# A change to a kernel

A Trainium2 kernel in raw Bass. Each change is traced through the code before it is run; then its result is given, and at the end why.

## The inputs

From the reference program:

~~~python
kernel_name = 'mk_adj_preln_d1_adj_r2_1c3452'
~~~

The reference program's inputs, by name, type and shape:

~~~text
x: float32 [2048, 256]
adj: int32 [2048, 2048]
nodemask: int32 [2048]
L0_gnn_h_target: float32 [2048, 256]
L0_gnn_ln1_scale: float32 [256]
L0_gnn_ln1_bias: float32 [256]
L0_gnn_Wq: float32 [256, 256]
L0_gnn_bq: float32 [256]
L0_gnn_Wk: float32 [256, 256]
L0_gnn_bk: float32 [256]
L0_gnn_Wv: float32 [256, 256]
L0_gnn_bv: float32 [256]
L0_gnn_Wo: float32 [256, 256]
L0_gnn_bo: float32 [256]
L0_gnn_ln2_scale: float32 [256]
L0_gnn_ln2_bias: float32 [256]
L0_gnn_W1: float32 [256, 1024]
L0_gnn_W2: float32 [1024, 256]
~~~

## The kernel

This version passes the check below. Parts that the changes do not touch are left out, as marked.

~~~python
from contextlib import ExitStack
import concourse.bass as bass
from concourse import mybir
F32 = mybir.dt.float32
BF16 = mybir.dt.bfloat16
I32 = mybir.dt.int32
U32 = mybir.dt.uint32
ACT = mybir.ActivationFunctionType
ALU = mybir.AluOpType
AX_X = mybir.AxisListType.X
P = 128
HEADS = 8
HD = 32
EPS = 1e-5
MASKED = -(2.0 ** 100)
LIMIT = 2.0e17
CLAMP = 60.0
CHUNK = 512
TILES = CHUNK // P
RSQRT_GUESS = 0x5F3759DF
NEWTON = 3
WARM = 2
HALF = 2
SLOTS = 10
KEYS = 24
REST = KEYS - SLOTS
OFF, WHO, END = KEYS, KEYS + 1, KEYS + 2
RING = 3
PLACES = SLOTS + 1
EXPONENT = 0x7F800000
BIG = 2.0 ** 40
def graph_attention(nc, x, adj, nodemask, h_target, ln1_scale, ln1_bias, Wq, bq, Wk, bk, Wv, bv, Wo, bo,
                    ln2_scale, ln2_bias, W1, W2, out):
    S, D = x.shape
    FF = W1.shape[1]
    NCH = S // CHUNK
    ST = S // P
    NP = ST // 2
    DC = D // P
    FC = FF // P
    GROUPS = D // P
    PER = P // HD
    PAIRS = PER // 2
    QSCALE = float(HD) ** -0.5
    WIDE = D + HEADS
    FIRST_KEY = P * 127
    ROUNDS = ST + 5
# ... lines 48 to 51 left out
    kv_saved = nc.dram_tensor("kv_saved", [S, 2 * D], F32).ap()
    kv_rows = kv_saved.rearrange("(n p) d -> p n d", p=P)
    with ExitStack() as ctx:
        def sb(name, shape, dt, scope=ctx):
            return scope.enter_context(nc.sbuf_tensor(name, shape, dt))
        def sem(name):
            return ctx.enter_context(nc.semaphore(name))
        def psum(name):
            return ctx.enter_context(nc.psum_tensor(name, [P, 2, CHUNK], F32))
# ... lines 61 to 68 left out
        context_ps, attended_ps = turned[:, 0, 0:D], turned[:, 0, D:2 * D]
        VECTORS = (ln1_scale, ln1_bias, bo, ln2_scale, ln2_bias, bv)
        NV = DC * len(VECTORS) + ST
        ident = sb("ident", [P, P], F32)
        powers = sb("powers", [P, ST, P], BF16)
        before = sb("before", [P, P], F32)
# ... lines 75 to 87 left out
        rest_col = sb("rest_col", [P, DC], F32)
        warm = sb("warm", [P, ROUNDS], F32)
        stats = sb("stats", [P, TILES, 6], F32)
        moments = sb("moments", [P, ST, 2], F32)
        second = sb("second", [P, ST, 2], F32)
        second_t = sb("second_t", [P, ST, 2], F32)
        shift = sb("shift", [P, ST, 1], F32)
        spread = sb("spread", [P, ST, 1], F32)
        newton = sb("newton", [P, TILES, 1], F32)
        rstd = sb("rstd", [P, ST, 1], F32)
        shift_t = sb("shift_t", [P, ST, 1], F32)
        rstd_t = sb("rstd_t", [P, ST, 1], F32)
        stats_y = sb("stats_y", [P, 2, 6], F32)
        moments_y = sb("moments_y", [P, 2, 2, 2], F32)
        rstd_y = sb("rstd_y", [P, 2, 2, 1], F32)
        minus_half = sb("minus_half", [P, TILES], F32)
        shift_y = sb("shift_y", [P, 2, 2, 1], F32)
        bk_row = sb("bk_row", [P, D], F32)
        bq_row = sb("bq_row", [P, D], F32)
        wq = sb("wq", [P, DC, D], F32)
        wo = sb("wo", [P, DC, D], F32)
        w1 = sb("w1", [P, DC, FF], F32)
        w2 = sb("w2", [P, FC, D], F32)
        ht2 = sb("ht2", [P, DC, S], F32)
        q_rows = sb("q_rows", [P, ST, D], F32)
        sums_inverse = sb("sums_inverse", [P, ST, HEADS], F32)
# ... lines 114 to 133 left out
        top = sb("top", [P, 2, P], I32, main)
        left = sb("left", [P, 2, P], F32, main)
        owner = sb("owner", [P, 2, 2, P], F32, main)
        owner_from = sb("owner_from", [P, 2, P], F32, main)
        owner_T = sb("owner_T", [P, 2, 2, P], F32, main)
        with ExitStack() as late:
            near = sb("near", [P, RING, PLACES, 2 * D], F32, late)
            logits = sb("logits", [P, PLACES, HEADS], F32, late)
            values = sb("values", [P, PLACES, WIDE], F32, late)
            context = sb("context", [P, D], F32, late)
            context_T = sb("context_T", [P, DC, P], F32, late)
            y = sb("y", [P, TILES, D], F32, late)
            xr = sb("xr", [P, 2, 2, D], F32, late)
            with ExitStack() as last:
                yT = sb("yT", [P, 2, DC, 2 * P], F32, last)
                hidden = sb("hidden", [P, FC, 2 * P], F32, last)
                result = sb("result", [P, 2, 2, D], F32, last)
            with ExitStack() as targets:
                ht = sb("ht", [P, ST, D], F32, targets)
        with ExitStack() as early:
            xs = sb("xs", [P, ST, D], F32, early)
            hsT = sb("hsT", [P, 2, DC, CHUNK], F32, early)
            wkv = sb("wkv", [P, DC, 2 * D], F32, early)
            kv_out = sb("kv_out", [P, 2, TILES, 2 * D], F32, early)
        main.close()
# ... lines 159 to 235 left out
        summed_up = sem("summed_up")
        inverted = sem("inverted")
# ... lines 238 to 241 left out
        y_copied = sem("y_copied")
        measured = sem("measured")
        rooted_y = sem("rooted_y")
# ... lines 245 to 253 left out
        tested = sem("tested")
# ... lines 255 to 285 left out
        def rows_of(c):
            return slice(c * TILES, (c + 1) * TILES)
        def half_of(h):
            return slice(h * TILES // HALF, (h + 1) * TILES // HALF)
        def cols_of(c):
            return slice(c * CHUNK, (c + 1) * CHUNK)
        def pair_of(e):
            return slice(2 * e, 2 * e + 2)
        def row_vector(v):
            return v.rearrange("(o d) -> o d", o=1).to_broadcast([P, D])
        def query_bank(e):
            return e % 2 if e < NP - 2 else 1
        def load_flag(engine, name):
            engine.wait_ge(flag_made, 1)
            engine.sem_inc(gate[name], 1)
            return engine.value_load(flag[0:1, 0:1], min_val=0, max_val=1)
        CHUNK_STEPS = 2 * TILES + 2
        HALF_STEPS = 2 * TILES // HALF + 2
        TARGET_STEPS = 2 * TILES
        ROOTS_H = 3
        ROOTS_T = 4
        KV_STORES = (32, 48)
        LEVEL_STEPS = 10
        RANK_STEPS = 12
        SHARE_STEPS = 16
        SCORE_STEPS = 4
        MEASURE_STEPS = 2
        ROOT_STEPS = 4
        SLOW_MIX = 6 + 3 * NEWTON + 5
        def source_steps(c):
            return CHUNK_STEPS * (c - 1) + HALF * HALF_STEPS if c else 0
        def pair_in(n, first):
            e = (n - first) // 2
            return e if (n - first) % 2 == 0 and 0 <= e < NP else None
        def levelled_in(n):
            return pair_in(n, -4)
        def ranked_in(n):
            return pair_in(n, -3)
        def owned_in(n):
            return pair_in(n, -2)
        def shared_in(n):
            return pair_in(n, -1)
        def normed_in(n):
            return pair_in(n, 2)
        def widened_in(n):
            return pair_in(n, 3)
        def narrowed_in(n):
            return pair_in(n, 4)
        def finished_in(n):
            return pair_in(n, 6)
        FIRST_SQUARES = 5
        FIRST_ADJ = 5
# ... lines 338 to 399 left out
        def _(pool):
            def load_adj(m):
                if m >= TILES:
                    pool.wait_ge(worded, m // 2 - 1)
                pool.dma_start(adjacency[:, m % TILES, :], adj_rows[m]).then_inc(adj_in[m % TILES], 16)
            def roots_of(ts, signal, done, variance, mean, root, centre):
                nc.gpsimd.tensor_tensor(root[:, ts, :], variance, minus_half[:, 0:ts.stop - ts.start, None], ALU.pow
                                        ).then_inc(signal, 1)
                pool.wait_ge(signal, done + 1)
                nc.gpsimd.tensor_tensor(centre[:, ts, :], mean, root[:, ts, :], ALU.mult).then_inc(signal, 1)
                pool.wait_ge(signal, done + 2)
                nc.gpsimd.tensor_scalar(centre[:, ts, :], centre[:, ts, :], -1.0, None, ALU.mult).then_inc(signal, 1)
            def root_half(h):
                ts = half_of(h)
                pool.wait_ge(norm_h, HALF_STEPS * (h + 1))
                roots_of(ts, rooted_h, ROOTS_H * h, spread[:, ts, :], second[:, ts, 0:1], rstd, shift)
            def root_source(c):
                ts = rows_of(c)
                pool.wait_ge(norm_h, source_steps(c + 1))
                roots_of(ts, rooted_h, ROOTS_H * (HALF + c - 1), spread[:, ts, :], second[:, ts, 0:1], rstd, shift)
            def root_target(c):
                ts, done = rows_of(c), ROOTS_T * c
                pool.wait_ge(norm_t, TARGET_STEPS * (c + 1))
                nc.gpsimd.tensor_scalar(rstd_t[:, ts, :], second_t[:, ts, 1:2], EPS, None, ALU.add).then_inc(rooted_t, 1)
                pool.wait_ge(rooted_t, done + 1)
                roots_of(ts, rooted_t, done + 1, rstd_t[:, ts, :], second_t[:, ts, 0:1], rstd_t, shift_t)
            def root_pair(e):
                pool.wait_ge(measured, MEASURE_STEPS * 2 * (e + 1))
                if e >= 2:
                    pool.wait_ge(normed_y, 2 * (e - 1))
                nc.gpsimd.tensor_scalar(rstd_y[:, e % 2], moments_y[:, e % 2, :, 1:2], EPS, None, ALU.add
                                        ).then_inc(rooted_y, 1)
                pool.wait_ge(rooted_y, ROOT_STEPS * e + 1)
                nc.gpsimd.tensor_tensor(rstd_y[:, e % 2], rstd_y[:, e % 2], minus_half[:, 0:2, None], ALU.pow
                                        ).then_inc(rooted_y, 1)
                pool.wait_ge(rooted_y, ROOT_STEPS * e + 2)
                nc.gpsimd.tensor_tensor(shift_y[:, e % 2], moments_y[:, e % 2, :, 0:1], rstd_y[:, e % 2], ALU.mult
                                        ).then_inc(rooted_y, 1)
                pool.wait_ge(rooted_y, ROOT_STEPS * e + 3)
                nc.gpsimd.tensor_scalar(shift_y[:, e % 2], shift_y[:, e % 2], -1.0, None, ALU.mult
                                        ).then_inc(rooted_y, 1)
            nc.gpsimd.memset(ident[:], 0.0).then_inc(made, 1)
            pool.dma_start(vec_rows[NV - ST:NV, :], nodemask.rearrange("(n p) -> n p", p=P)).then_inc(nodes_in, 16)
            pool.wait_ge(made, 1)
            nc.gpsimd.affine_select(out=ident[:], in_=ident[:], compare_op=ALU.not_equal, fill=1.0, base=0,
                                    pattern=[[-1, P]], channel_multiplier=1).then_inc(made, 1)
            nc.gpsimd.memset(minus_half[:], -0.5).then_inc(made, 1)
            nc.gpsimd.memset(powers[:], 0.0).then_inc(made, 1)
            nc.gpsimd.memset(before[:], 1.0).then_inc(made, 1)
            nc.gpsimd.memset(upto[:], 1.0).then_inc(made, 1)
            nc.gpsimd.iota(count_int[:], [[1, P]], base=0, channel_multiplier=0).then_inc(counts_made, 1)
            nc.gpsimd.iota(lane_int[:, 0:1], [[1, 1]], base=0, channel_multiplier=1).then_inc(counts_made, 1)
            nc.gpsimd.iota(lane_int[:, 1:2], [[1, 1]], base=1, channel_multiplier=1).then_inc(counts_made, 1)
            pool.wait_ge(made, 6)
            nc.gpsimd.affine_select(out=before[:], in_=before[:], compare_op=ALU.is_ge, fill=0.0, base=-1,
# ... lines 455 to 478 left out
            def gather(n, slots):
                for s in slots:
                    if s == SLOTS:
                        pool.wait_ge(shared, SHARE_STEPS * (n // 2) + 13)
                        ids = far_index[:, n:n + 1]
                    else:
                        ids = index[:, n, s:s + 1]
                    pool.indirect_dma_start(
                        out=near[:, n % RING, s, :], out_offset=None, in_=kv_saved,
                        in_offset=bass.IndirectOffsetOnAxis(ap=ids.bitcast(U32), axis=0),
                        bounds_check=S - 1, oob_is_err=False
                    ).then_inc((far_in if s == SLOTS else near_in)[n % RING], 16)
            def free_ring(n):
                if n < RING:
                    for parity in range(2):
                        pool.wait_ge(kv_stored[parity], KV_STORES[parity])
                else:
                    pool.wait_ge(weighed, n - RING + 1)
                pool.wait_ge(indexed, 2 * (n // 2) + 2)
# ... lines 498 to 521 left out
        def _(act):
# ... lines 523 to 525 left out
            def rectify(ts):
                for t in ts:
                    nc.scalar.activation(xs[:, t, :], xs[:, t, :], ACT.Relu, bias=shift[:, t, :]
                                         ).then_inc(rectified, 1)
            def rectify_half(h):
                act.wait_ge(centred, h + 1)
                rectify(range(h * TILES // HALF, (h + 1) * TILES // HALF))
            def rectify_chunk(c):
                act.wait_ge(centred, HALF + c)
                rectify(range(c * TILES, (c + 1) * TILES))
            def normalise(ts):
                for t in ts:
                    nc.scalar.activation(xs[:, t, :], xs[:, t, :], ACT.Identity, bias=shift[:, t, :],
                                         scale=rstd[:, t, :]).then_inc(normed_h, 1)
            def normalise_half(h):
                act.wait_ge(rooted_h, ROOTS_H * (h + 1))
                normalise(range(h * TILES // HALF, (h + 1) * TILES // HALF))
            def normalise_source(c):
                act.wait_ge(rooted_h, ROOTS_H * (HALF + c))
                normalise(range(c * TILES, (c + 1) * TILES))
            def normalise_target(c):
                act.wait_ge(rooted_t, ROOTS_T * (c + 1))
                for t in range(c * TILES, (c + 1) * TILES):
                    nc.scalar.activation(ht[:, t, :], ht[:, t, :], ACT.Identity, bias=shift_t[:, t, :],
                                         scale=rstd_t[:, t, :]).then_inc(normed_t, 1)
            def source_affine(c):
                act.wait_ge(x_turned, c + 1)
                if c == 0:
                    act.wait_ge(columns_made, 1)
                if c >= 2:
                    act.wait_ge(kv_projected, TILES * (c - 1))
                for d in range(DC):
                    nc.scalar.activation(hsT[:, c % 2, d, :], wide[:, d, :], ACT.Identity, bias=beta1[:, d:d + 1],
                                         scale=gamma1[:, d:d + 1]).then_inc(x_affine, 1)
            def values_out(*ts):
                for n in ts:
                    c, t = n // TILES, n % TILES
                    if n == 0:
                        act.wait_ge(nodes_made, 1)
                    if c >= 2 and t == 0:
                        act.wait_ge(kv_stored[c % 2], 16)
                    act.wait_ge(kv_projected, n + 1)
                    nc.scalar.activation(kv_out[:, c % 2, t, D:2 * D], turned[:, n % 2, 0:D], ACT.Copy,
                                         scale=nodes[:, n:n + 1]).then_inc(v_out, 1)
            def target_affine(c):
                act.wait_ge(t_turned, c + 1)
                if c == 0:
                    act.wait_ge(rest_made, 2)
                for d in range(DC):
                    nc.scalar.activation(ht2[:, d, cols_of(c)], wide[:, d, :], ACT.Identity,
                                         bias=rest_col[:, d:d + 1], scale=gamma1[:, d:d + 1]).then_inc(t_affine, 1)
            def load_exp(at):
                nc.scalar.activation(warm[:, at:at + 1], ident[:, 0:1], ACT.Exp).then_inc(warmed, 1)
            def square(m):
                act.wait_ge(adj_in[m % TILES], 16 * (m // TILES + 1))
                nc.scalar.activation(adjacency[:, m % TILES, :], adjacency[:, m % TILES, :], ACT.Square,
                                     accum_out=squares[:, m:m + 1]).then_inc(squared, 1)
            def place_query(n):
                act.wait_ge(q_out, n // 2 + 1)
                if n:
                    act.wait_ge(scored, SCORE_STEPS * (n - 1) + 2)
                else:
                    act.wait_ge(k_out, ST)
                nc.scalar.copy(query_ps, q_rows[:, n, :]).then_inc(query_in, 1)
            act.wait_ge(made, 2)
            load_exp(0)
# ... lines 592 to 617 left out
            act.wait_ge(rows_in, 32)
            nc.scalar.mul(bq_row[:], bq_row[:], QSCALE).then_inc(q_scaled, 1)
            values_out(9)
            normalise_target(1)
            values_out(10)
            act.wait_ge(wq_in, 16)
            nc.scalar.mul(wq[:], wq[:], QSCALE).then_inc(q_scaled, 1)
            values_out(11)
            square(2)
# ... lines 627 to 638 left out
            def exponentials(n):
                act.wait_ge(scored, SCORE_STEPS * (n + 1))
                if n:
                    act.wait_ge(weighed, n)
                nc.scalar.activation(weights, logits[:].rearrange("p s h -> p (s h)"), ACT.Exp).then_inc(exped, 1)
            def weights_to_sum(n):
                if n:
                    act.wait_ge(summed_up, n)
                nc.scalar.activation(values[:, :, D:WIDE], logits[:], ACT.Exp).then_inc(exped, 1)
            def divide(n):
                act.wait_ge(inverted, n + 1)
                if n:
                    act.wait_ge(context_turned, n)
                for h in range(HEADS):
                    hs = slice(h * HD, (h + 1) * HD)
                    nc.scalar.activation(context[:, hs], acc[:, hs], ACT.Copy, scale=sums_inverse[:, n, h:h + 1]
                                         ).then_inc(divided, 1)
            def norm_pair(e):
                act.wait_ge(rooted_y, ROOT_STEPS * (e + 1))
                for t in range(2):
                    at = (2 * e + t) % TILES
                    nc.scalar.activation(y[:, at, :], y[:, at, :], ACT.Identity, bias=shift_y[:, e % 2, t, :],
                                         scale=rstd_y[:, e % 2, t, :]).then_inc(normed_y, 1)
            def affine_pair(e):
                act.wait_ge(y_turned, e + 1)
                if e >= 2:
                    act.wait_ge(narrowed, 2 * (e - 1))
                for d in range(DC):
                    nc.scalar.activation(yT[:, e % 2, d, :], turned[:, 0, d * 2 * P:(d + 1) * 2 * P], ACT.Identity,
                                         bias=beta2_col[:, d:d + 1], scale=gamma2_col[:, d:d + 1]
                                         ).then_inc(y_affine, 1)
            def gelu(e, parts):
                for f in parts:
                    act.wait_ge(widened, FC // 2 * e + f + 1)
                    if e and f == 0:
                        act.wait_ge(narrowed, 2 * e)
                    nc.scalar.activation(hidden[:, 2 * f:2 * f + 2, :],
                                         wide[:, f % 2, :].rearrange("p (f t) -> p f t", f=2), ACT.Gelu_apprx_tanh
                                         ).then_inc(gelu_out, 1)
            def copy_context(n):
                act.wait_ge(context_turned, n + 1)
                if n:
                    act.wait_ge(attended, n)
                nc.scalar.copy(context_T[:].rearrange("p d t -> p (d t)"), context_ps).then_inc(context_out, 1)
            def copy_y(n):
                act.wait_ge(attended, n + 1)
                if n >= TILES:
                    act.wait_ge(y_turned, n // 2 - 1)
                nc.scalar.copy(y[:, n % TILES, :], attended_ps).then_inc(y_copied, 1)
            for n in range(0, ROUNDS, 2):
                e = narrowed_in(n)
                if 0 < n <= ST:
                    divide(n - 1)
                if n + 1 < ST:
                    place_query(n + 1)
                if e is not None:
                    gelu(e, (2,))
                if 0 < n <= ST:
                    copy_context(n - 1)
                if e is not None:
                    gelu(e, (3,))
                    if n < ST:
                        load_exp(n)
                if n < ST:
                    exponentials(n)
                if n and n + FIRST_SQUARES < ST:
                    square(n + FIRST_SQUARES)
                if 0 < n <= ST:
                    copy_y(n - 1)
                if n < ST:
                    weights_to_sum(n)
                e = normed_in(n)
                if e is not None:
                    norm_pair(e)
                m = n + 1
                e = widened_in(m)
                if m + 1 < ST:
                    place_query(m + 1)
                if e is not None:
                    affine_pair(e)
                if m <= ST:
                    divide(m - 1)
                if m < ST:
                    exponentials(m)
                if m <= ST:
                    copy_context(m - 1)
                if m < ST:
                    weights_to_sum(m)
                if e is not None:
                    gelu(e, (0, 1))
                if m <= ST:
                    copy_y(m - 1)
                if m + FIRST_SQUARES < ST:
                    square(m + FIRST_SQUARES)
            general = load_flag(act, "act")
            with act.If(general):
                act.wait_ge(slow_loaded, 16 * 4)
                for g in range(GROUPS):
                    for half in range(2):
                        act.wait_ge(slow_k_turned, 2 * g + half + 1)
                        nc.scalar.copy(slow_kT[:, g, half * (S // 2):(half + 1) * (S // 2)],
                                       (wide if half == 0 else lines)[:].rearrange("p a t -> p (a t)")
                                       ).then_inc(slow_k_out, 1)
                act.sem_inc(slow_copied, 1)
                act.sem_inc(slow_out, 1)
                row = slow_logits[:].rearrange("p a s -> p (a s)")
                with act.Fori(0, ST) as j:
                    act.wait_ge(slow_q_turned, j + 1)
                    act.sem_inc(gate["act"], 1)
                    nc.scalar.copy(slow_qT[:].rearrange("p g t -> p (g t)"), small[:, 0, 0:D]).then_inc(slow_q_out, 1)
                    for h in range(HEADS):
                        act.wait_ge(slow_maxed, j * (2 * HEADS) + 2 * h + 2)
                        nc.scalar.activation(row, row, ACT.Exp, bias=slow_max[:, 1:2]).then_inc(slow_exped, 1)
                        act.wait_ge(slow_turned, j * HEADS + h + 2)
                        for b in range(2):
# ... lines 754 to 756 left out
                        if h % PER == PER - 1:
                            act.wait_ge(slow_done, j * HEADS + h + 1)
                            nc.scalar.copy(slow_context[:, h // PER, :], turned[:, 0, 0:P]).then_inc(slow_out, 1)
                    act.wait_ge(slow_y_turned, j + 1)
                    nc.scalar.copy(slow_yT[:].rearrange("p d t -> p (d t)"), small[:, 1, 0:DC * P]
# ... lines 762 to 768 left out
        def _(dve):
            def row_stats(src, t0, into, into0, signal, done, tiles=TILES):
                for t in range(tiles):
                    nc.vector.bn_stats(stats[:, t, :], src[:, t0 + t, :]).then_inc(signal, 1)
                dve.wait_ge(signal, done + tiles)
                for t in range(tiles):
                    nc.vector.bn_aggr(into[:, into0 + t, :], stats[:, t, :]).then_inc(signal, 1)
                dve.wait_ge(signal, done + 2 * tiles)
            def centre_rows(ts, done, tiles):
                row_stats(xs, ts.start, moments, ts.start, norm_x, done, tiles)
                nc.vector.tensor_scalar(shift[:, ts, :], moments[:, ts, 0:1], -1.0, None, ALU.mult
                                        ).then_inc(centred, 1)
            def centre_half(h):
                dve.wait_ge(x_in_half[h], 16)
                centre_rows(half_of(h), 2 * TILES // HALF * h, TILES // HALF)
            def centre(c):
                dve.wait_ge(x_in[c], 16)
                centre_rows(rows_of(c), 2 * TILES * c, TILES)
            def norm_rows(ts, base, tiles):
                dve.wait_ge(rectified, ts.stop)
                row_stats(xs, ts.start, second, ts.start, norm_h, base, tiles)
                nc.vector.tensor_scalar(spread[:, ts, :], moments[:, ts, 1:2], EPS, EPS * EPS, ALU.mult, ALU.add
                                        ).then_inc(norm_h, 1)
                dve.wait_ge(norm_h, base + 2 * tiles + 1)
                nc.vector.tensor_tensor(spread[:, ts, :], spread[:, ts, :], second[:, ts, 1:2], ALU.add
                                        ).then_inc(norm_h, 1)
            def norm_half(h):
                norm_rows(half_of(h), HALF_STEPS * h, TILES // HALF)
            def norm_source(c):
                norm_rows(rows_of(c), source_steps(c), TILES)
            def norm_target(c):
                dve.wait_ge(ht_in[c], 16)
                row_stats(ht, c * TILES, second_t, c * TILES, norm_t, TARGET_STEPS * c)
            def keys_out(c, ts):
                if c == 0:
                    dve.wait_ge(rows_in, 32)
                if c >= 2:
                    dve.wait_ge(kv_stored[c % 2], 16)
                for t in ts:
                    n = c * TILES + t
                    dve.wait_ge(kv_projected, n + 1)
                    nc.vector.scalar_tensor_tensor(out=kv_out[:, c % 2, t, 0:D], in0=lines[:, n % 2, 0:D],
                                                   scalar=nodes[:, n:n + 1], in1=bk_row[:], op0=ALU.mult, op1=ALU.add
                                                   ).then_inc(k_out, 1)
            def queries_out(e):
                dve.wait_ge(q_projected, e + 1)
                if e == 0:
                    dve.wait_ge(bias_made, 1)
                nc.vector.tensor_tensor(q_rows[:, pair_of(e), :],
                                        turned[:, query_bank(e), :].rearrange("p (t d) -> p t d", t=2),
                                        bq_row[:, None, :].to_broadcast([P, 2, D]), ALU.add).then_inc(q_out, 1)
            def make_rest():
                dve.wait_ge(rest_projected, 1)
                nc.vector.tensor_tensor(added_col[:], bo_col, small[:, 1, 0:DC], ALU.add).then_inc(rest_made, 1)
                dve.wait_ge(rest_made, 1)
                nc.vector.tensor_tensor(rest_col[:], added_col[:], beta1, ALU.add).then_inc(rest_made, 1)
            def make_bias():
                dve.wait_ge(bias_projected, 1)
                dve.wait_ge(q_scaled, 2)
                nc.vector.tensor_tensor(bq_row[:], bq_row[:], shifted, ALU.subtract).then_inc(bias_made, 1)
            def make_counts():
                dve.wait_ge(counts_made, 3)
                nc.vector.tensor_copy(count0[:], count_int[:]).then_inc(counts_made, 1)
                nc.vector.tensor_copy(lane[:], lane_int[:]).then_inc(counts_made, 1)
                nc.vector.tensor_scalar(place_bits[:], count_int[:], 16, None, ALU.logical_shift_left
                                        ).then_inc(counts_made, 1)
                dve.wait_ge(counts_made, 5)
                nc.vector.tensor_scalar(count1[:], count0[:], 1.0, None, ALU.add).then_inc(counts_made, 1)
                nc.vector.tensor_copy(sorted_keys[:, :, WHO:WHO + 1], lane[:, None, 1:2].to_broadcast([P, ST, 1])
                                      ).then_inc(counts_made, 1)
                dve.wait_ge(counts_made, 8)
# ... lines 840 to 855 left out
            def find_levels(e):
                for level in range(3):
                    find_level(e, level)
# ... lines 859 to 873 left out
            def make_index(e):
                ts = pair_of(e)
                nc.vector.tensor_scalar(index[:, ts, :], sorted_keys[:, ts, 0:KEYS].bitcast(I32), 16, None,
                                        ALU.logical_shift_right).then_inc(indexed, 1)
                nc.vector.tensor_scalar(bound[:, ts, 0:SLOTS], sorted_keys[:, ts, 0:SLOTS], BIG, -BIG / 2, ALU.mult, ALU.add
                                        ).then_inc(bounded, 1)
                dve.wait_ge(indexed, 2 * e + 1)
                first = e * 2 < RING
                nc.vector.tensor_scalar(index[:, ts, :], index[:, ts, :], -FIRST_KEY, 0 if first else None, ALU.add,
                                        *([ALU.max] if first else [])).then_inc(indexed, 1)
            def share_a(e):
                ts, done = pair_of(e), SHARE_STEPS * e
                nc.vector.tensor_scalar(far_valid_t[:], sorted_keys[:, ts, SLOTS:KEYS], 1.0, None, ALU.is_ge
                                        ).then_inc(shared, 1)
                dve.wait_ge(shared, done + 1)
                nc.vector.tensor_reduce(over[:, ts], far_valid_t[:], AX_X, ALU.add).then_inc(shared, 1)
            def take_offsets(e):
                dve.wait_ge(offset_made, e + 1)
                nc.vector.tensor_copy(sorted_keys[:, pair_of(e), OFF:END + 1:2], offsets_ps.rearrange("p k t -> p t k")
                                      ).then_inc(shared, 1)
# ... lines 894 to 907 left out
            def take_shared(e):
# ... lines 909 to 915 left out
                for t in range(2):
                    nc.vector.scalar_tensor_tensor(out=picked[:, t, :], in0=count0[:, 0:REST], scalar=far_rank[:, t:t + 1],
                                                   in1=moved[:, t, 0:REST], op0=ALU.is_equal, op1=ALU.mult,
                                                   accum_out=far_key[:, 2 * e + t:2 * e + t + 1]).then_inc(shared, 1)
                dve.wait_ge(shared, done + 11)
                nc.vector.tensor_scalar(far_index[:, ts], far_key[:, ts].bitcast(I32), 16, None, ALU.logical_shift_right
# ... lines 922 to 928 left out
            def own_sums(e):
                if e >= 2:
                    dve.wait_ge(summed_up, 2 * e - 2)
                for t in range(2):
                    nc.vector.tensor_scalar(owner_T[:, e % 2, t, :], count1[:], moved[:, t, REST + 1:REST + 2], None,
                                            ALU.is_equal).then_inc(shared, 1)
# ... lines 935 to 989 left out
            def score(n):
                dve.wait_ge(far_query_in, n + 1)
                dve.wait_ge(near_in[n % RING], 16 * SLOTS * (n // RING + 1))
                rows = near[:, n % RING, 0:SLOTS, 0:D]
                nc.vector.tensor_tensor(rows, rows,
                                        query_ps[:, None, :].to_broadcast([P, SLOTS, D]), ALU.mult).then_inc(scored, 1)
                dve.wait_ge(far_in[n % RING], 16 * (n // RING + 1))
                row = near[:, n % RING, SLOTS, 0:D]
                nc.vector.tensor_tensor(row, row, far_query, ALU.mult).then_inc(scored, 1)
            def sum_scores(n):
                done = SCORE_STEPS * n
                if n:
                    dve.wait_ge(exped, 2 * n)
                dve.wait_ge(scored, done + 2)
                nc.vector.tensor_reduce(logits[:],
                                        near[:, n % RING, :, 0:D].rearrange("p s (h i) -> p s h i", i=HD), AX_X, ALU.add
                                        ).then_inc(scored, 1)
            def clamp(n):
                done = SCORE_STEPS * n
                if n % 2 == 0:
                    dve.wait_ge(bounded, n // 2 + 1)
                    dve.wait_ge(shared, SHARE_STEPS * (n // 2) + 14)
                dve.wait_ge(scored, done + 3)
                nc.vector.scalar_tensor_tensor(out=logits[:], in0=logits[:], scalar=CLAMP,
                                               in1=bound[:, n, :, None].to_broadcast([P, PLACES, HEADS]),
                                               op0=ALU.min, op1=ALU.min).then_inc(scored, 1)
            def weigh(n):
                dve.wait_ge(exped, 2 * n + 1)
                if n:
                    dve.wait_ge(summed_up, n)
                nc.vector.tensor_tensor(values[:, :, 0:D].rearrange("p s (h i) -> p s h i", i=HD),
                                        near[:, n % RING, :, D:2 * D].rearrange("p s (h i) -> p s h i", i=HD),
                                        weights.rearrange("p (s h) -> p s h", h=HEADS)[:, :, :, None].to_broadcast(
                                            [P, PLACES, HEADS, HD]), ALU.mult).then_inc(weighed, 1)
            def invert(n):
                dve.wait_ge(summed_up, n + 1)
                nc.vector.reciprocal(sums_inverse[:, n, :], acc[:, D:WIDE]).then_inc(inverted, 1)
            def measure(n):
                e, t = n // 2, n % 2
                dve.wait_ge(y_copied, n + 1)
                nc.vector.bn_stats(stats_y[:, t, :], y[:, n % TILES, :]).then_inc(measured, 1)
                dve.wait_ge(measured, MEASURE_STEPS * n + 1)
                nc.vector.bn_aggr(moments_y[:, e % 2, t, :], stats_y[:, t, :]).then_inc(measured, 1)
            def finish(e):
                dve.wait_ge(x_again[e % 2], 16 * (e // 2 + 1))
                if e >= 2:
                    dve.wait_ge(stored[e % 2], 16 * (e // 2))
                for t in range(2):
                    n = 2 * e + t
                    dve.wait_ge(narrowed, 2 * e + 2)
                    nc.vector.scalar_tensor_tensor(out=result[:, e % 2, t, :], in0=turned[:, 1, t * D:(t + 1) * D],
                                                   scalar=nodes[:, n:n + 1], in1=xr[:, e % 2, t, :], op0=ALU.mult,
                                                   op1=ALU.add).then_inc(finished, 1)
            def test_ranges():
                every = near[:, 0, 0, 0:ST * KEYS].rearrange("p (n k) -> p n k", k=KEYS)
                nc.vector.tensor_scalar(every, sorted_keys[:, :, 0:KEYS], 1.0, None, ALU.is_ge).then_inc(tested, 1)
                nc.vector.tensor_scalar(bad[:, ST:2 * ST], sorted_keys[:, :, END], float(P), None, ALU.is_gt
                                        ).then_inc(tested, 1)
                nc.vector.tensor_scalar(bad[:, 2 * ST + 4:3 * ST + 4], sorted_keys[:, :, 0], 1.0, None, ALU.is_lt
                                        ).then_inc(tested, 1)
                inverses = sums_inverse[:].rearrange("p n h -> p (n h)")
                nc.vector.tensor_reduce(bad[:, 2 * ST:2 * ST + 1], inverses, AX_X, ALU.max).then_inc(tested, 1)
                nc.vector.tensor_reduce(bad[:, 2 * ST + 1:2 * ST + 2], inverses, AX_X, ALU.min).then_inc(tested, 1)
                dve.wait_ge(tested, 5)
                nc.vector.tensor_reduce(counted[:], every, AX_X, ALU.add).then_inc(tested, 1)
                nc.vector.tensor_scalar(bad[:, 2 * ST + 2:2 * ST + 3], bad[:, 2 * ST:2 * ST + 1], LIMIT, None, ALU.is_gt
                                        ).then_inc(tested, 1)
                nc.vector.tensor_scalar(bad[:, 2 * ST + 3:2 * ST + 4], bad[:, 2 * ST + 1:2 * ST + 2], 1.0 / LIMIT, None,
                                        ALU.is_lt).then_inc(tested, 1)
                dve.wait_ge(tested, 8)
                nc.vector.tensor_tensor(bad[:, 0:ST], counted[:], squares[:], ALU.not_equal).then_inc(tested, 1)
                nc.vector.tensor_copy(bad[:, 2 * ST:2 * ST + 2], bad[:, 2 * ST + 2:2 * ST + 4]).then_inc(tested, 1)
                dve.wait_ge(tested, 10)
                nc.vector.tensor_reduce(bad_all[:], bad[:], AX_X, ALU.max).then_inc(tested, 1)
            def make_flag():
                dve.wait_ge(bad_turned, 1)
                nc.vector.tensor_reduce(bad_one[:], small[0:1, 1, 0:P], AX_X, ALU.max).then_inc(tested, 1)
                dve.wait_ge(tested, 12)
                nc.vector.tensor_scalar(flag[:], bad_one[:], 0.0, None, ALU.is_gt).then_inc(flag_made, 1)
            for n in range(ROUNDS):
# ... lines 1070 to 1083 left out
                if n == 0:
                    queries_out(4)
                    queries_out(5)
                e = finished_in(n)
                if e is not None:
                    finish(e)
                if s is not None:
                    own_places(s)
                if c is not None:
                    own_sums(c)
                if n < ST:
                    weigh(n)
                e = normed_in(n)
                if e is not None:
                    measure(2 * e)
                    measure(2 * e + 1)
                e = levelled_in(n)
                if e is not None:
                    find_levels(e)
                e = ranked_in(n)
                if e is not None:
                    rank_keys(e)
                    make_index(e)
                    share_a(e)
                if n == 1:
                    queries_out(6)
                if n == 2:
                    queries_out(7)
# ... lines 1112 to 1116 left out
            with dve.If(general):
# ... lines 1118 to 1120 left out
                with dve.Fori(0, ST) as j:
# ... lines 1122 to 1127 left out
                    for h in range(HEADS):
# ... lines 1129 to 1131 left out
                        for b in range(2):
                            nc.vector.scalar_tensor_tensor(out=slow_logits[:, b], in0=slow_adj[:, b], scalar=MASKED,
                                                           in1=(wide, lines)[b][:].rearrange("p a t -> p (a t)"),
                                                           op0=ALU.mult, op1=ALU.add).then_inc(slow_masked, 1)
                        dve.wait_ge(slow_masked, j * (PAIRS * HEADS) + 2 * h + 3)
                        nc.vector.tensor_reduce(slow_max[:, 0:1], row, AX_X, ALU.max).then_inc(slow_maxed, 1)
# ... lines 1138 to 1140 left out
                        dve.wait_ge(slow_exped, n + 1)
                        nc.vector.tensor_reduce(slow_sum[:, 0:1], row, AX_X, ALU.add).then_inc(slow_scaled, 1)
                        dve.wait_ge(slow_scaled, j * (3 * HEADS) + 3 * h + 1)
                        nc.vector.reciprocal(slow_sum[:, 1:2], slow_sum[:, 0:1]).then_inc(slow_scaled, 1)
# ... lines 1145 to 1153 left out
                    dve.wait_ge(slow_mixed, base + 1)
                    nc.vector.bn_stats(stats[:, 0, :], y_).then_inc(slow_mixed, 1)
                    dve.wait_ge(slow_mixed, base + 2)
                    dve.sem_inc(gate["dve"], 1)
                    nc.vector.bn_aggr(second[:, 0, :], stats[:, 0, :]).then_inc(slow_mixed, 1)
                    dve.wait_ge(slow_mixed, base + 3)
                    nc.vector.tensor_scalar(sv, second[:, 0, 1:2], EPS, None, ALU.add).then_inc(slow_mixed, 1)
                    dve.wait_ge(slow_mixed, base + 4)
                    nc.vector.tensor_scalar(sr.bitcast(I32), sv.bitcast(I32), 1, None, ALU.arith_shift_right
# ... lines 1163 to 1167 left out
                    for k in range(NEWTON):
                        nc.vector.tensor_tensor(sn, sr, sr, ALU.mult).then_inc(slow_mixed, 1)
                        dve.wait_ge(slow_mixed, base + 7 + 3 * k)
                        nc.vector.scalar_tensor_tensor(out=sn, in0=sv, scalar=-0.5, in1=sn, op0=ALU.mult, op1=ALU.mult
# ... lines 1172 to 1178 left out
                    dve.wait_ge(slow_mixed, base + 7 + 3 * NEWTON)
                    nc.vector.tensor_tensor(y_, y_, slow_gamma[:], ALU.mult).then_inc(slow_mixed, 1)
                    dve.wait_ge(slow_mixed, base + 8 + 3 * NEWTON)
                    nc.vector.tensor_tensor(y_, y_, slow_beta[:], ALU.add).then_inc(slow_mixed, 1)
                    dve.wait_ge(slow_mixed, base + 9 + 3 * NEWTON)
                    nc.vector.tensor_scalar(y_, y_, nodes[:, bass.ds(j, 1)], None, ALU.mult).then_inc(slow_mixed, 1)
                    dve.wait_ge(slow_mixed, base + 10 + 3 * NEWTON)
                    dve.wait_ge(slow_stored, j * 16 + 16)
                    dve.sem_inc(gate["dve"], 1)
                    nc.vector.tensor_tensor(slow_result[:], y_, slow_x[:], ALU.add).then_inc(slow_mixed, 1)
                    dve.wait_ge(slow_mixed, base + 11 + 3 * NEWTON)
                    dve.wait_ge(slow_narrowed, j + 1)
# ... lines 1191 to 1193 left out
        def _(pe):
            def turn(dst, src, t0, signal, ready):
                for t in range(TILES):
                    pe.wait_ge(ready, t0 + t + 1)
                    for d in range(DC):
                        mm = pe.transpose(dst[:, d, t * P:(t + 1) * P], src[:, t0 + t, d * P:(d + 1) * P], ident[:])
                mm.then_inc(signal, 1)
            def turn_source(c):
                if c:
                    pe.wait_ge(x_affine, DC * c)
                turn(wide, xs, c * TILES, x_turned, normed_h)
            def turn_target(c):
                if c == 0:
                    pe.wait_ge(x_affine, DC * NCH)
                else:
                    pe.wait_ge(t_affine, DC * c)
                turn(wide, ht, c * TILES, t_turned, normed_t)
# ... lines 1211 to 1240 left out
            def project_bias():
                pe.wait_ge(q_scaled, 2)
                pe.wait_ge(rest_made, 2)
                for d in range(DC):
                    mm = pe.matmul(shifted, added_col[:, d:d + 1].to_broadcast([P, P]), wq[:, d, :],
                                   start=(d == 0), stop=(d == DC - 1))
                mm.then_inc(bias_projected, 1)
            def project_rest():
                pe.wait_ge(wo_in, 16)
                pe.wait_ge(columns_made, 1)
                for g in range(DC):
                    for d in range(DC):
                        mm = pe.matmul(small[:, 1, g:g + 1], wo[:, d, g * P:(g + 1) * P], bv_col[:, d:d + 1],
                                       start=(d == 0), stop=(d == DC - 1))
                mm.then_inc(rest_projected, 1)
            def put_in_words(e):
                pe.wait_ge(squared, 2 * e + 2)
                if e == 0:
                    pe.wait_ge(made, 8 + ST)
                else:
                    pe.wait_ge(levels, LEVEL_STEPS * (e - 1) + 3)
                at = 2 * e % TILES
                for b in range(ST):
                    mm = pe.matmul(words, powers[:, b, :], adjacency[:, at:at + 2, b * P:(b + 1) * P],
                                   start=(b == 0), stop=(b == ST - 1))
                mm.then_inc(worded, 1)
            def make_offsets(e):
                pe.wait_ge(shared, SHARE_STEPS * e + 2)
                if e == 0:
                    pe.wait_ge(made, 8)
                    pe.wait_ge(bias_made, 1)
                for k, triangle in enumerate((before, upto)):
                    mm = pe.matmul(offsets_ps[:, k, :], triangle[:], over[:, pair_of(e)], start=True, stop=True)
                mm.then_inc(offset_made, 1)
            def move_shared(e):
                pe.wait_ge(shared, SHARE_STEPS * e + 7)
                if e == 0:
                    pe.wait_ge(counts_made, 8)
                for t in range(2):
                    mm = pe.matmul(moved_ps[:, t, :], owner[:, e % 2, t, :], sorted_keys[:, 2 * e + t, SLOTS:WHO + 1],
                                   start=True, stop=True)
                mm.then_inc(moved_made, 1)
            def spread_query(n):
                pe.wait_ge(shared, SHARE_STEPS * (n // 2) + 6 + n % 2)
                pe.wait_ge(query_in, n + 1)
                pe.matmul(far_query, owner[:, n // 2 % 2, n % 2, :], q_rows[:, n, :], start=True, stop=True
                          ).then_inc(far_query_in, 1)
# ... lines 1288 to 1291 left out
            def warm_up(products_):
                for n in range(products_):
                    pe.matmul(turned[:, 1, :], ident[:], ident[:, None, :].to_broadcast([P, TILES, P]), start=True, stop=True)
# ... lines 1295 to 1327 left out
            def sum_up(n):
                pe.wait_ge(exped, 2 * (n + 1))
                pe.wait_ge(weighed, n + 1)
                if n:
                    pe.wait_ge(divided, HEADS * n)
                for s in range(SLOTS):
                    pe.matmul(acc, ident[:], values[:, s, :], start=(s == 0), stop=False)
                pe.wait_ge(shared, SHARE_STEPS * (n // 2) + 15 + n % 2)
                pe.matmul(acc, owner_T[:, n // 2 % 2, n % 2, :], values[:, SLOTS, :], start=False, stop=True
                          ).then_inc(summed_up, 1)
            def turn_context(n):
                pe.wait_ge(divided, HEADS * (n + 1))
                if n:
                    pe.wait_ge(y_copied, n)
                if normed_in(n) is not None:
                    pe.wait_ge(y_affine, DC * (normed_in(n) + 1))
                for d in range(DC):
                    mm = pe.transpose(context_ps[:, d * P:(d + 1) * P], context[:, d * P:(d + 1) * P], ident[:])
                mm.then_inc(context_turned, 1)
            def attend(n):
                pe.wait_ge(context_out, n + 1)
                for d in range(DC):
                    pe.matmul(attended_ps[:, d * P:(d + 1) * P], ht2[:, d, n * P:(n + 1) * P], ident[:],
                              start=(d == 0), stop=False)
                for d in range(DC):
                    mm = pe.matmul(attended_ps, context_T[:, d, :], wo[:, d, :], start=False, stop=(d == DC - 1))
                mm.then_inc(attended, 1)
            def turn_y(e):
                pe.wait_ge(normed_y, 2 * (e + 1))
                pe.wait_ge(y_copied, 2 * e + 2)
                for t in range(2):
                    at = (2 * e + t) % TILES
                    for d in range(DC):
                        mm = pe.transpose(turned[:, 0, d * 2 * P + t * P:d * 2 * P + (t + 1) * P],
                                          y[:, at, d * P:(d + 1) * P], ident[:])
                mm.then_inc(y_turned, 1)
# ... lines 1364 to 1505 left out
_INS = ['x', 'adj', 'nodemask', 'L0_gnn_h_target', 'L0_gnn_ln1_scale', 'L0_gnn_ln1_bias', 'L0_gnn_Wq', 'L0_gnn_bq',
        'L0_gnn_Wk', 'L0_gnn_bk', 'L0_gnn_Wv', 'L0_gnn_bv', 'L0_gnn_Wo', 'L0_gnn_bo', 'L0_gnn_ln2_scale',
        'L0_gnn_ln2_bias', 'L0_gnn_W1', 'L0_gnn_W2']
def kernel(**inputs):
# ... lines 1510 to 1515 left out
    for name in _INS:
        a = _np.ascontiguousarray(inputs[name])
        arrays[f"in_{name}"] = a
        args.append(nc.dram_tensor(f"in_{name}", a.shape, _mybir.dt.from_np(a.dtype), kind="ExternalInput").ap())
    shape = inputs['x'].shape
    args.append(nc.dram_tensor("out_0", shape, _mybir.dt.float32, kind="ExternalOutput").ap())
# ... lines 1522 to 1525 left out
~~~

## The check

Each version is built for the chip and then run in the instruction-level simulator with its race detector on. The run must end, and the outputs must be finite and agree with the reference within bounds. A version can fail by a data race, a semaphore race, a deadlock, NaN or inf, wrong values, a read of memory that it has not written, or a refusal by the build. The simulator fills memory that was never written with NaN and refuses most reads of bytes that still belong to an earlier tile.

## Change 1, to the kernel above

~~~diff
--- before.py
+++ after.py
@@ -97,7 +97,7 @@
         rstd = sb("rstd", [P, ST, 1], F32)
         shift_t = sb("shift_t", [P, ST, 1], F32)
         rstd_t = sb("rstd_t", [P, ST, 1], F32)
-        stats_y = sb("stats_y", [P, 2, 6], F32)
+        sum_y = sb("sum_y", [P, 2, 2, 1], F32)
         moments_y = sb("moments_y", [P, 2, 2, 2], F32)
         rstd_y = sb("rstd_y", [P, 2, 2, 1], F32)
         minus_half = sb("minus_half", [P, TILES], F32)
@@ -143,6 +143,7 @@
             context = sb("context", [P, D], F32, late)
             context_T = sb("context_T", [P, DC, P], F32, late)
             y = sb("y", [P, TILES, D], F32, late)
+            squared_y = sb("squared_y", [P, D], F32, late)
             xr = sb("xr", [P, 2, 2, D], F32, late)
             with ExitStack() as last:
                 yT = sb("yT", [P, 2, DC, 2 * P], F32, last)
@@ -310,7 +311,7 @@
         SHARE_STEPS = 16
         SCORE_STEPS = 4
         MEASURE_STEPS = 2
-        ROOT_STEPS = 4
+        ROOT_STEPS = 3
         SLOW_MIX = 6 + 3 * NEWTON + 5
         def source_steps(c):
             return CHUNK_STEPS * (c - 1) + HALF * HALF_STEPS if c else 0
@@ -427,16 +428,13 @@
                 pool.wait_ge(measured, MEASURE_STEPS * 2 * (e + 1))
                 if e >= 2:
                     pool.wait_ge(normed_y, 2 * (e - 1))
-                nc.gpsimd.tensor_scalar(rstd_y[:, e % 2], moments_y[:, e % 2, :, 1:2], EPS, None, ALU.add
+                nc.gpsimd.tensor_scalar(rstd_y[:, e % 2], moments_y[:, e % 2, :, 1:2], 1.0 / D, EPS, ALU.mult, ALU.add
                                         ).then_inc(rooted_y, 1)
                 pool.wait_ge(rooted_y, ROOT_STEPS * e + 1)
                 nc.gpsimd.tensor_tensor(rstd_y[:, e % 2], rstd_y[:, e % 2], minus_half[:, 0:2, None], ALU.pow
                                         ).then_inc(rooted_y, 1)
                 pool.wait_ge(rooted_y, ROOT_STEPS * e + 2)
                 nc.gpsimd.tensor_tensor(shift_y[:, e % 2], moments_y[:, e % 2, :, 0:1], rstd_y[:, e % 2], ALU.mult
-                                        ).then_inc(rooted_y, 1)
-                pool.wait_ge(rooted_y, ROOT_STEPS * e + 3)
-                nc.gpsimd.tensor_scalar(shift_y[:, e % 2], shift_y[:, e % 2], -1.0, None, ALU.mult
                                         ).then_inc(rooted_y, 1)
             nc.gpsimd.memset(ident[:], 0.0).then_inc(made, 1)
             pool.dma_start(vec_rows[NV - ST:NV, :], nodemask.rearrange("(n p) -> n p", p=P)).then_inc(nodes_in, 16)
@@ -684,7 +682,15 @@
                 act.wait_ge(attended, n + 1)
                 if n >= TILES:
                     act.wait_ge(y_turned, n // 2 - 1)
-                nc.scalar.copy(y[:, n % TILES, :], attended_ps).then_inc(y_copied, 1)
+                nc.scalar.activation(y[:, n % TILES, :], attended_ps, ACT.Copy, accum_out=sum_y[:, n // 2 % 2, n % 2, :]
+                                     ).then_inc(y_copied, 1)
+            def measure(n):
+                e, t = n // 2, n % 2
+                act.wait_ge(y_copied, n + 1)
+                nc.scalar.mul(moments_y[:, e % 2, t, 0:1], sum_y[:, e % 2, t, :], -1.0 / D).then_inc(measured, 1)
+                act.wait_ge(measured, MEASURE_STEPS * n + 1)
+                nc.scalar.activation(squared_y[:], y[:, n % TILES, :], ACT.Square, bias=moments_y[:, e % 2, t, 0:1],
+                                     accum_out=moments_y[:, e % 2, t, 1:2]).then_inc(measured, 1)
             for n in range(0, ROUNDS, 2):
                 e = narrowed_in(n)
                 if 0 < n <= ST:
@@ -707,6 +713,8 @@
                     copy_y(n - 1)
                 if n < ST:
                     weights_to_sum(n)
+                if 0 < n <= ST:
+                    measure(n - 1)
                 e = normed_in(n)
                 if e is not None:
                     norm_pair(e)
@@ -728,6 +736,7 @@
                     gelu(e, (0, 1))
                 if m <= ST:
                     copy_y(m - 1)
+                    measure(m - 1)
                 if m + FIRST_SQUARES < ST:
                     square(m + FIRST_SQUARES)
             general = load_flag(act, "act")
@@ -1024,12 +1033,6 @@
             def invert(n):
                 dve.wait_ge(summed_up, n + 1)
                 nc.vector.reciprocal(sums_inverse[:, n, :], acc[:, D:WIDE]).then_inc(inverted, 1)
-            def measure(n):
-                e, t = n // 2, n % 2
-                dve.wait_ge(y_copied, n + 1)
-                nc.vector.bn_stats(stats_y[:, t, :], y[:, n % TILES, :]).then_inc(measured, 1)
-                dve.wait_ge(measured, MEASURE_STEPS * n + 1)
-                nc.vector.bn_aggr(moments_y[:, e % 2, t, :], stats_y[:, t, :]).then_inc(measured, 1)
             def finish(e):
                 dve.wait_ge(x_again[e % 2], 16 * (e // 2 + 1))
                 if e >= 2:
@@ -1047,6 +1050,7 @@
                                         ).then_inc(tested, 1)
                 nc.vector.tensor_scalar(bad[:, 2 * ST + 4:3 * ST + 4], sorted_keys[:, :, 0], 1.0, None, ALU.is_lt
                                         ).then_inc(tested, 1)
+                dve.wait_ge(inverted, ST)
                 inverses = sums_inverse[:].rearrange("p n h -> p (n h)")
                 nc.vector.tensor_reduce(bad[:, 2 * ST:2 * ST + 1], inverses, AX_X, ALU.max).then_inc(tested, 1)
                 nc.vector.tensor_reduce(bad[:, 2 * ST + 1:2 * ST + 2], inverses, AX_X, ALU.min).then_inc(tested, 1)
@@ -1093,10 +1097,6 @@
                     own_sums(c)
                 if n < ST:
                     weigh(n)
-                e = normed_in(n)
-                if e is not None:
-                    measure(2 * e)
-                    measure(2 * e + 1)
                 e = levelled_in(n)
                 if e is not None:
                     find_levels(e)
~~~

### Trace

1. The diff, hunk by hunk.
 - `stats_y` goes, `sum_y` [P,2,2,1] comes.
 - `squared_y` [P,D] enters `late` between `y` and `xr`.
 - `ROOT_STEPS` goes from 4 to 3.
 - Pool `root_pair`: the first operation becomes `* 1/D + EPS`, and the closing negation with its wait goes.
 - ACT `copy_y` becomes an activation Copy with `accum_out=sum_y`; ACT gains `measure`, touching `y_copied`, `measured`, `moments_y` and `squared_y`.
 - ACT calls `measure(n - 1)` in even rounds before `norm_pair`, and `measure(m - 1)` in odd rounds after `copy_y`.
 - DVE loses `measure` and its two calls, and `test_ranges` gains `dve.wait_ge(inverted, ST)`.

2. Arithmetic. The new column 0 is `sum_y * (-1/D)`, which is minus the mean. Square computes (y + bias)^2, so column 1 is the sum of squared deviations. Pool forms column1/D + EPS, raises it to -0.5, and `shift_y` = (-mean) * rstd. That is the bias `norm_pair` needs, so dropping the multiplication by -1 is matched by the sign in `measure`. No other printed line reads `moments_y`.

3. Operands. Copy reads `attended_ps` in PSUM and writes fp32 SBUF. The accumulator output is [P,1] after the indices `n // 2 % 2, n % 2`. `square` already uses an accumulator output on ACT. The Square bias is a [P,1] fp32 SBUF pointer, which the Trainium skill's ScalarE page allows. The pool operation stays in SBUF. All shapes agree: `rstd_y[:, e % 2]` is [P,2,1], as is `moments_y[:, e % 2, :, 1:2]`.

4. Counts on `measured`. Sample n=0: the mul makes 1, the wait is 1, Square makes 2. n=1: wait 3, final 4. `root_pair(0)` waits for 2*2*1 = 4. n=7: wait 15, final 16, and `root_pair(3)` waits for 16. n=15: wait 31, final 32, and `root_pair(7)` waits for 32. Odd rounds m=1..15 give samples 0,2,..,14; even rounds n=2..16 give 1,3,..,15. Every sample is measured once, in order, by one engine.

5. Counts on `rooted_y`. Pair e waits for 3e+1 and 3e+2 and ends at 3e+3. `norm_pair(e)` waits for 3(e+1): 3 for e=0, 24 for e=7. Could pair 1's first increment mix with pair 0's last? `root_pair(1)` waits for `measured` 8. ACT reaches sample 2 at m=3, after `norm_pair(0)` at n=2 has waited for `rooted_y` 3. The increments are therefore ordered.

6. Does ACT now wait on itself through the pool? At n=2 the order is `copy_y(1)`, `weights_to_sum(2)`, `measure(1)`, `norm_pair(0)`. Sample 0 was measured at m=1, so `measured` reaches 4 by ACT's own increments, and only then does `norm_pair(0)` wait. At n=16, `measure(15)` precedes `norm_pair(7)`. The waits inside `measure` are on ACT's own earlier increments. Pool's round order is partly left out, but ACT already stood at this same wait on `rooted_y`. DVE's `weigh(n)`, which formerly preceded the measuring, needs `exped` 2n+1, and ACT issues that earlier in the round. No cycle is created.

7. Same-engine hazards on ACT. ACT program order is not trusted for read after write. The mul reads `sum_y` after `act.wait_ge(y_copied, n + 1)`, which the Copy's completion raises. Square reads the bias after `measured` 2n+1. `squared_y` is overwritten by sample n+1 only after `measured` 2n+3, which counts Square of sample n. `sum_y` slot (0,0), used by n=0 and n=4, was read by a mul already waited for.

8. Can `moments_y` be overwritten while Pool reads it? Pair 2 reuses slot 0; sample 4 is measured at m=5. ACT passed `norm_pair(0)` at n=2, which waited for all three root operations of pair 0. Samples 12 and 13 against pair 4 work the same way. For `y`, `norm_pair(e)` overwrites only after Pool saw `measured` 4(e+1), so both Squares have finished. The reuse of a `y` slot by `copy_y(4)` keeps its wait for `y_turned` 1, which comes after both normalisations of pair 0.

9. What did the removed `dve.wait_ge(y_copied, n + 1)` also order on DVE? `y_copied` 16 followed `divided`, which followed `inverted`, so it covered the reciprocal writes that `test_ranges` reduces. The new `dve.wait_ge(inverted, ST)` stands before both reductions of `inverses`: 16 increments from `invert(0..15)`. The call lines are left out. The test needs all 16 reciprocals, which places `invert(15)` ahead of it on the same queue.

10. `every` overwrites `near` slot 0, columns 0..383, and sample 15 uses slot 15 % 3 = 0, whose columns 256..511 are read by `weigh(15)`. This write comes before the new wait. `invert(15)` holds the queue until `summed_up` 16, and `sum_up(15)` waited for `weighed` 16, so the read has completed. The in-loop hazards on `logits`, `values` and `acc` have their own waits: `exped` 2n, `summed_up` n, and `divided` on PE. None leaned on `y_copied`.

11. Placement. With D=256 and ST=16, `near` takes 3*11*512*4 = 67584 bytes. The early tensors take 16384 + 8192 + 4096 + 16384 = 45056 and stay under `near`, so moving the later tensors by 1024 creates no overlap with them. `xr`, `yT`, `hidden`, `result` and `ht` move together, and the overlay of `ht` on the `last` group keeps its offsets. `squared_y` overlaps neither; it is write-only scratch. Growth is about 1 KiB. Several allocations are left out, so the total cannot be formed.

12. The general branch. DVE reaches it after `finish(7)`, which waits for `narrowed` 16, downstream of `norm_pair(7)` and so of the last write to `squared_y`. ACT itself gets there after its loop. Its `stats` and `second` buffers are untouched.

13. Weighing. No fault was reached. The riskiest new dependence is the read of `sums_inverse` in `test_ranges` without the old indirect fence; `dve.wait_ge(inverted, ST)` closes it. The ACT chain is closed by `act.wait_ge(measured, MEASURE_STEPS * n + 1)`. What remains is the unformed SBUF total and the hidden call lines. The forecast is that the version passes.

Verdict before the run: it passes the check (chance of passing: 88 in 100).

### Result

The version passed the check. It also gave the right result on a Trainium2 chip.

## Why change 1 passed

A near version failed with a data race:

~~~text
RaceCondition: Single-core race (core 0)
READ(sums_inverse) without proper synchronization with prior op WRITE(sums_inverse) which is DVE instruction #579, but this READ is only synchronized with DVE instructions through #578.
Prior Instruction I-2960 : DVE Reciprocal wait:S[summed_up]>=16 out=[dt.float32@sums_inverse_set+120:[[128, 128], [1, 8]]] in=[dt.float32@lines_set+768:[[1024, 128], [1, 8]]]  update:S[inverted]++1
Current Instruction I-2970 : DVE TensorReduce out=[dt.float32@bad_set+32:[[52, 128], [1, 1]]] in=[dt.float32@sums_inverse_set:[[128, 128], [1, 128]]] op=AluOpType.max axis=AxisListType.X  update:S[tested]++1
~~~

From that version to this one:

~~~diff
--- before.py
+++ after.py
@@ -1051,4 +1051,5 @@
                 nc.vector.tensor_scalar(bad[:, 2 * ST + 4:3 * ST + 4], sorted_keys[:, :, 0], 1.0, None, ALU.is_lt
                                         ).then_inc(tested, 1)
+                dve.wait_ge(inverted, ST)
                 inverses = sums_inverse[:].rearrange("p n h -> p (n h)")
                 nc.vector.tensor_reduce(bad[:, 2 * ST:2 * ST + 1], inverses, AX_X, ALU.max).then_inc(tested, 1)
~~~

The weakest place is `test_ranges`. It reduces all of `sums_inverse` on DVE, and the last slice of that tensor comes from the `nc.vector.reciprocal` in `invert(15)` on the same engine. In the kernel before the change, `measure(15)` on DVE ran `dve.wait_ge(y_copied, n + 1)`, a wait for 16. That count lies downstream of `inverted` 16 by way of `divide`, the context turn, `attend` and `copy_y`, so it fenced the reciprocals as a side effect. The change moves `measure` to ACT and removes that fence. `dve.wait_ge(inverted, ST)` replaces it directly: 16 increments, one per `invert`.

The near version differs by that line alone. Its message names the pair: Reciprocal I-2960, DVE #579, which waits for `summed_up` 16 and writes 8 floats, and TensorReduce I-2970, which reads all 128 floats while synchronized only through #578. Only the last reciprocal is uncovered.

The deciding rule is stated by the message and by the Trainium skill's VectorE page: program order on DVE does not make a read after write safe, and a semaphore does. The same page reports that one intervening DVE operation also removed the stale read in its tests. The near version has such operations between the pair, so harm on the chip is unclear there (not run).

The trace in hindsight. The forecast was right. Step 9 decided it: it asked what the removed `y_copied` wait had also ordered, and found the 16 reciprocals and the new wait. Recounted: `measured` ends at 32, `rooted_y` at 24, and `near` takes 67584 bytes against 45056 for the early tensors. Steps 9 and 10 rested on left-out call lines for `invert` and `test_ranges`; the message confirms that the last reciprocal precedes the reduction. Step 6 rested on an unseen Pool round order, and step 11 left the SBUF total open. The pass settles both for this build and simulated run, as no deadlock and no lack of space appeared.

To carry over. When a block with a wait moves off an engine, list every later read or write on that engine which the wait covered through a chain, including reads of the engine's own writes, and find for each a wait that covers it, direct or through a chain, or an explicit drain.
